# A change to a kernel

A Trainium2 kernel in raw Bass. Each change is traced through the code before it is run; then its result is given, and at the end why.

## The inputs

The reference program's inputs, by name, type and shape:

~~~text
dense_ctx: float32 [2048, 16]
ids: int32 [2048, 40]
tbl_0: float32 [125000, 64]
tbl_1: float32 [1000, 64]
tbl_2: float32 [12500, 64]
tbl_3: float32 [1000, 64]
tbl_4: float32 [125000, 64]
tbl_5: float32 [1250, 64]
tbl_6: float32 [125000, 64]
tbl_7: float32 [1250, 64]
tbl_8: float32 [1000, 64]
tbl_9: float32 [1000, 64]
tbl_10: float32 [1000, 64]
tbl_11: float32 [1000, 64]
tbl_12: float32 [1000, 64]
tbl_13: float32 [1000, 64]
tbl_14: float32 [1000, 64]
tbl_15: float32 [1250, 64]
tbl_16: float32 [1250, 64]
tbl_17: float32 [12500, 64]
tbl_18: float32 [1000, 64]
tbl_19: float32 [1000, 64]
tbl_20: float32 [1250, 64]
tbl_21: float32 [1000, 64]
tbl_22: float32 [1000, 64]
tbl_23: float32 [1250, 64]
tbl_24: float32 [12500, 64]
tbl_25: float32 [12500, 64]
tbl_26: float32 [12500, 64]
tbl_27: float32 [1250, 64]
tbl_28: float32 [1000, 64]
tbl_29: float32 [1000, 64]
tbl_30: float32 [12500, 64]
tbl_31: float32 [1250, 64]
tbl_32: float32 [12500, 64]
tbl_33: float32 [1250, 64]
tbl_34: float32 [1250, 64]
tbl_35: float32 [1250, 64]
tbl_36: float32 [1250, 64]
tbl_37: float32 [1250, 64]
tbl_38: float32 [1250, 64]
tbl_39: float32 [1250, 64]
W_top1: float32 [796, 512]
b_top1: float32 [512]
W_top2: float32 [512, 256]
b_top2: float32 [256]
W_top3: float32 [256, 1]
L0_rec_W: float32 [780, 64, 64]
~~~

## The kernel

This version passes the check below.

~~~python
import concourse.bass as bass
from concourse import mybir
from contextlib import ExitStack
BATCH, FIELDS, DIM = 2048, 40, 64
PAIRS = FIELDS * (FIELDS - 1) // 2
DENSE, H1, H2 = 16, 512, 256
P = 128
CB = 512
CHUNKS = BATCH // CB
SUB = CB // P
T = FIELDS // 2
FT = 4
FF = 2 * FT
ROW_TILES = []
SUMB = 4
PRING = 8
LAG = 2
UBUF = 3
GRING = 4
SLOT = 10
WRING = 5
ZSTEPS = 32
ZTWO = 2
TSTEPS = T // 2
M1, M2 = H1 // P, H2 // P
TOP_GROUPS = M1 + M2 + 1
TRANSPOSE_LEAD = 2
LANDING = 9
FIELD_STEPS = 3.8
def pair(i, j):
    return i * FIELDS - i * (i + 1) // 2 + (j - i - 1)
def make_steps():
    steps, units, n_units = [], [], 0
    for t in range(T):
        cols = [("col", k, t) for k in range(FT if t in ROW_TILES else 0, t)]
        if t in ROW_TILES:
            apart = len(cols) // SUB
            at = n_units
            n_units += FT
            for s in range(SUB):
                steps.append(("row", t, s))
                units.append(at)
                for x in cols[s * apart:(s + 1) * apart if s + 1 < SUB else None]:
                    steps.append(x)
                    units.append(n_units)
                    n_units += 1
        else:
            for x in cols:
                steps.append(x)
                units.append(n_units)
                n_units += 1
        if t % 2:
            steps.append(("half", t - 1))
            units.append(n_units)
            n_units += 1
    return steps, units, n_units
STEPS, UNITS, N_UNITS = make_steps()
N = len(STEPS)
WSLOTS = N_UNITS // SLOT
assert WSLOTS * SLOT == N_UNITS and WSLOTS % WRING == 0
COLUMNS = [n for n, s in enumerate(STEPS) if s[0] != "row"]
ROWS = [n for n, s in enumerate(STEPS) if s[0] == "row"]
BATCHES = len(COLUMNS) // SUMB
assert BATCHES * SUMB == len(COLUMNS)
GROUPS = -(-len(COLUMNS) // ZSTEPS)
GROUP_BATCHES = ZSTEPS // SUMB
ROW_BLOCK = GROUPS if ROWS else None
ZG = GROUPS + (1 if ROWS else 0)
LAST_BLOCK = GROUPS - 1
DENSE_ROW = 96
LASTK = DENSE_ROW + DENSE
H2_BLOCK = 3
def unit_span(n):
    return UNITS[n], UNITS[n] + (FT if STEPS[n][0] == "row" else 1)
for n in range(N):
    lo, hi = unit_span(n)
    assert lo // (WRING * SLOT) == (hi - 1) // (WRING * SLOT)
SLOT_DONE = [max(n for n in range(N) if unit_span(n)[0] < (x + 1) * SLOT and unit_span(n)[1] > x * SLOT)
             for x in range(WSLOTS)]
def z_place(m, h):
    g = m // ZSTEPS
    s = 2 * (m - g * ZSTEPS) + h
    ways = 3 if g == GROUPS - 1 else 4
    return g, s % ways, s // ways
TILES_OF = [z_place(m, h)[:2] for m in range(len(COLUMNS)) for h in (0, 1)]
TOPS = ([(1, m, q, q == ZG - 1) for m in range(M1) for q in range(ZG)] +
        [(2, m, q, q == M1 - 1) for m in range(M2) for q in range(M1)] +
        [(3, 0, q, q == M2 - 1) for q in range(M2)])
def top_group(item):
    layer, m, _, _ = item
    return {1: 0, 2: M1, 3: M1 + M2}[layer] + m
def make_needs():
    needs = {}
    for n, s in enumerate(STEPS):
        for t in ((s[1], s[2]) if s[0] == "col" else (s[1],) if s[0] == "row" else (s[1], s[1] + 1)):
            needs.setdefault(t // 2, n)
    return needs
NEEDS = make_needs()
def issue_step(c, f):
    i, j = f // 4, f % 4
    before = NEEDS[i - 1] if i else NEEDS[i] - 4
    in_time = c * N + before + j * (NEEDS[i] - before) / 4 - (14 if c else 4)
    return max(0, int(min(in_time, FIELD_STEPS * (c * FIELDS + f))))
def make_order():
    out = []
    transposes = []
    for c in range(CHUNKS):
        for i in range(TSTEPS):
            issued = issue_step(c, 4 * i + 3)
            at = max(min(c * N + NEEDS[i] - TRANSPOSE_LEAD, issued + LANDING), c * N - N + 1, i > 0)
            assert at >= issued or not issued
            transposes.append((at, c, i))
    sums = [(c, j) for c in range(CHUNKS) for j in range(BATCHES)]
    tops = []
    turns = []
    for c in range(CHUNKS):
        for n in range(N):
            while transposes and transposes[0][0] <= c * N + n:
                out.append(("transpose",) + transposes.pop(0)[1:])
            out.append(("pairs", c, n))
            if n in ROWS:
                out.append(("reduce", c, n))
                if n == ROWS[-1]:
                    turns.append((c * N + n + LAG, c))
            while turns and turns[0][0] <= c * N + n:
                out.append(("turn", turns.pop(0)[1]))
            while sums and sums[0][0] * N + COLUMNS[sums[0][1] * SUMB + SUMB - 1] + LAG <= c * N + n:
                at, j = sums.pop(0)
                out.append(("sum", at, j))
                if j == BATCHES - 1 or (j + 1) % GROUP_BATCHES == 0:
                    out.append(("copy z", at, j // GROUP_BATCHES))
                if j == BATCHES - 1:
                    tops = [("top", at, x) for x in TOPS]
                elif tops:
                    for _ in range(2 if tops[0][2][0] == 1 else 1):
                        if tops:
                            out.append(tops.pop(0))
    for _, c in turns:
        out.append(("turn", c))
    for at, j in sums:
        out.append(("sum", at, j))
        if j == BATCHES - 1 or (j + 1) % GROUP_BATCHES == 0:
            out.append(("copy z", at, j // GROUP_BATCHES))
    out += [("top", CHUNKS - 1, x) for x in TOPS]
    return out
ORDER = make_order()
USES = [o for o in ORDER if o[0] in ("pairs", "transpose", "turn")]
BUFFER = {o: i % UBUF for i, o in enumerate(USES)}
BEFORE = {o: USES[i - UBUF] if i >= UBUF else None for i, o in enumerate(USES)}
Z_COPIES = [(o[1], o[2] if o[0] == "copy z" else ROW_BLOCK) for o in ORDER if o[0] in ("copy z", "turn")]
Z_COPY = {x: i + 1 for i, x in enumerate(Z_COPIES)}
def pair_tower(nc, ids, tables, w_pairs, dense, w1, b1, w2, b2, w3, y):
    f32 = mybir.dt.float32
    i32, u32 = mybir.dt.int32, mybir.dt.uint32
    ALU = mybir.AluOpType
    ACT = mybir.ActivationFunctionType
    ctx = ExitStack()
    with ctx:
        def sb(name, shape, dt=f32):
            return ctx.enter_context(nc.sbuf_tensor(name, shape, dt))
        def sem(name):
            return ctx.enter_context(nc.semaphore(name))
        weights = sb("weights", [P, WRING * SLOT * P])
        index = sb("index", [P, CHUNKS * SUB * FIELDS], i32)
        first_fields = sb("first_fields", [P, 2, SUB, FF * DIM])
        gathered = sb("gathered", [P, GRING, SUB, P])
        emb = sb("emb", [P, 2 * T, CB])
        prod = sb("prod", [P, PRING, 2, CB])
        row_prod = sb("row_prod", [P, 2, FF * DIM])
        row_sums = sb("row_sums", [P, SUB, P])
        z = sb("z", [P, ZG + ZTWO, CB])
        h1 = sb("h1", [P, M1, CB])
        h2 = z[:, H2_BLOCK:H2_BLOCK + M2, :]
        ysb = sb("ysb", [1, CB])
        w12s = sb("w12s", [P, 2, ZG, P])
        w3s = sb("w3s", [P, M2])
        b1s = sb("b1s", [P, M1])
        b2s = sb("b2s", [P, M2])
        ident = sb("ident", [P, P])
        band = sb("band", [P, 62])
        u = ctx.enter_context(nc.psum_tensor("u", [P, UBUF, 2, CB], f32))
        zacc = ctx.enter_context(nc.psum_tensor("zacc", [P, CB], f32))
        tacc = ctx.enter_context(nc.psum_tensor("tacc", [P, CB], f32))
        index_loaded = sem("index_loaded")
        small_loaded = sem("small_loaded")
        w12_loaded = [sem(f"w12_loaded{i}") for i in (0, 1)]
        dense_loaded = sem("dense_loaded")
        ident_made = sem("ident_made")
        band_made = sem("band_made")
        w_loaded = [sem(f"w_loaded{i}") for i in range(WRING)]
        first_gathered = [sem(f"first_gathered{t}") for t in range(FT)]
        rows_gathered = [sem(f"rows_gathered{i}") for i in range(GRING)]
        rows_transposed = sem("rows_transposed")
        emb_ready = sem("emb_ready")
        rows_reduced = sem("rows_reduced")
        rows_turned = sem("rows_turned")
        u_ready = sem("u_ready")
        prod_ready = sem("prod_ready")
        sums_done = sem("sums_done")
        z_copied = sem("z_copied")
        top_ready = sem("top_ready")
        top_copied = sem("top_copied")
        out_stored = sem("out_stored")
        block = ctx.enter_context(nc.Block())
        def z_block(c, q):
            return z[:, q + (ZG * (c % 2) if q < ZTWO else 0), :]
        def last_accumulator(item):
            return (tacc[:, :], u[:, 0, 0, :], u[:, 0, 1, :])[top_group(item) % 3]
        def accumulator(c, item):
            return tacc[:, :] if c + 1 < CHUNKS else last_accumulator(item)
        def ring_use(c, t):
            return (c * (T - FT) + t - FT) // GRING
        @block.sync
        def _(sp):
            for c in range(CHUNKS):
                for s in range(WSLOTS):
                    if c or s >= WRING:
                        done = c * N + SLOT_DONE[s - WRING] if s >= WRING else (c - 1) * N + SLOT_DONE[s - WRING]
                        sp.wait_ge(u_ready, done + 1)
                    at = s % WRING * SLOT * P
                    sp.dma_start(weights[:, at:at + SLOT * P], w_pairs[s, :, :]).then_inc(w_loaded[s % WRING], 16)
        @block.gpsimd
        def _(pool):
            pool.dma_start(index[:, :], ids).then_inc(index_loaded, 16)
            pool.memset(ident[:, :], 0.0).then_inc(ident_made, 1)
            pool.wait_ge(ident_made, 1)
            pool.affine_select(out=ident[:, :], in_=ident[:, :], compare_op=ALU.not_equal, fill=1.0, base=0,
                               pattern=[[-1, P]], channel_multiplier=1).then_inc(ident_made, 1)
            pool.wait_ge(index_loaded, 16)
            for c in range(CHUNKS):
                for t in range(T):
                    if t < FT:
                        if c >= 2 and ROWS and t == 0:
                            pool.wait_ge(prod_ready, (c - 2) * N + ROWS[-1] + 1)
                        if c >= 2:
                            pool.wait_ge(rows_transposed, (c - 2) * TSTEPS + t // 2 + 1)
                    elif ring_use(c, t):
                        tile = c * (T - FT) + t - FT - GRING
                        pool.wait_ge(rows_transposed,
                                     tile // (T - FT) * TSTEPS + (tile % (T - FT) + FT) // 2 + 1)
                    for e in (0, 1):
                        if issue_step(c, 2 * t + e):
                            pool.wait_ge(prod_ready, issue_step(c, 2 * t + e))
                        for s in range(SUB):
                            col = (c * SUB + s) * FIELDS + 2 * t + e
                            if t < FT:
                                to = first_fields[:, c % 2, s, t * P + e * DIM:t * P + (e + 1) * DIM]
                                done = first_gathered[t]
                            else:
                                to = gathered[:, (t - FT) % GRING, s, e * DIM:(e + 1) * DIM]
                                done = rows_gathered[(t - FT) % GRING]
                            pool.indirect_dma_start(
                                out=to, out_offset=None, in_=tables[2 * t + e],
                                in_offset=bass.IndirectOffsetOnAxis(ap=index[:, col:col + 1].bitcast(u32), axis=0),
                            ).then_inc(done, 16)
        @block.scalar
        def _(act):
            act.dma_start(w3s[:, :], w3).then_inc(small_loaded, 16)
            act.dma_start(b1s[:, :], b1).then_inc(small_loaded, 16)
            act.dma_start(b2s[:, :], b2).then_inc(small_loaded, 16)
            def load_w12(b):
                if b % (M1 + M2) < M1:
                    act.dma_start(w12s[:, b % 2, :, :], w1[:, b % (M1 + M2), :, :]).then_inc(w12_loaded[b % 2], 16)
                else:
                    act.dma_start(w12s[:, b % 2, 0:M1, :], w2[:, b % (M1 + M2) - M1, :, :]
                                  ).then_inc(w12_loaded[b % 2], 16)
            load_w12(0)
            load_w12(1)
            def copy_emb(c, i, o):
                act.wait_ge(rows_transposed, c * TSTEPS + i + 1)
                if c >= 2:
                    act.wait_ge(prod_ready, (c - 1) * N)
                nc.scalar.activation(emb[:, c % 2 * T + 2 * i:c % 2 * T + 2 * i + 2, :], u[:, BUFFER[o], :, :],
                                     ACT.Copy).then_inc(emb_ready, 1)
            def copy_z(c, g):
                act.wait_ge(sums_done, c * BATCHES + min((g + 1) * GROUP_BATCHES, BATCHES))
                free_z(c, g)
                rows = DENSE_ROW if g == LAST_BLOCK else P
                nc.scalar.activation(z_block(c, g)[0:rows, :], zacc[0:rows, :], ACT.Copy).then_inc(z_copied, 1)
                if g == 2:
                    act.dma_start(z[DENSE_ROW:LASTK, LAST_BLOCK, :], dense[:, c * CB:(c + 1) * CB]
                                  ).then_inc(dense_loaded, 16)
            def free_z(c, g):
                if c and g >= ZTWO:
                    act.wait_ge(top_ready, (c - 1) * TOP_GROUPS +
                                (TOP_GROUPS if H2_BLOCK <= g < H2_BLOCK + M2 else M1))
            def copy_turned(c, o):
                act.wait_ge(rows_turned, c + 1)
                free_z(c, ROW_BLOCK)
                nc.scalar.activation(z_block(c, ROW_BLOCK), u[:, BUFFER[o], 0, :], ACT.Copy).then_inc(z_copied, 1)
            def copy_top(c, item):
                layer, m, _, _ = item
                group = top_group(item)
                acc = accumulator(c, item)
                act.wait_ge(top_ready, c * TOP_GROUPS + group + 1)
                if layer == 1:
                    if m == 0:
                        act.wait_ge(small_loaded, 3 * 16)
                    ins = nc.scalar.activation(h1[:, m, :], acc, ACT.Relu, bias=b1s[:, m:m + 1])
                elif layer == 2:
                    ins = nc.scalar.activation(h2[:, m, :], acc, ACT.Relu, bias=b2s[:, m:m + 1])
                else:
                    if c:
                        act.wait_ge(out_stored, c * 16)
                    ins = nc.scalar.activation(ysb[:, :], acc[0:1, :], ACT.Copy)
                ins.then_inc(top_copied, 1)
                if group < M1 + M2 and c * (M1 + M2) + group + 2 < CHUNKS * (M1 + M2):
                    load_w12(c * (M1 + M2) + group + 2)
                if layer == 3:
                    act.wait_ge(top_copied, (c + 1) * TOP_GROUPS)
                    act.dma_start(y[:, c * CB:(c + 1) * CB], ysb[:, :]).then_inc(out_stored, 16)
            for o in ORDER:
                if o[0] == "transpose":
                    copy_emb(o[1], o[2], o)
                elif o[0] == "copy z":
                    copy_z(o[1], o[2])
                elif o[0] == "turn":
                    copy_turned(o[1], o)
                elif o[0] == "top" and o[2][3]:
                    copy_top(o[1], o[2])
            act.wait_ge(out_stored, CHUNKS * 16)
        @block.vector
        def _(dve):
            dve.memset(band[:, :], 0.0).then_inc(band_made, 1)
            dve.wait_ge(band_made, 1)
            dve.memset(band[0:DIM, 30:31], 1.0).then_inc(band_made, 1)
            dve.memset(band[DIM:P, 31:32], 1.0).then_inc(band_made, 1)
            def multiply(c, n, o):
                step = STEPS[n]
                products = u[:, BUFFER[o], :, :]
                base = c % 2 * T
                dve.wait_ge(u_ready, c * N + n + 1)
                if step[0] == "row":
                    s = step[2]
                    x = first_fields[:, c % 2, s:s + 1, :].broadcast_to([P, 2, FF * DIM])
                    r = c * len(ROWS) + ROWS.index(n)
                    if r:
                        dve.wait_ge(rows_reduced, r)
                    if n == ROWS[0]:
                        for t in range(FT):
                            dve.wait_ge(first_gathered[t], (c + 1) * 2 * SUB * 16)
                    nc.vector.tensor_tensor(row_prod[:, :, :], products, x, ALU.mult).then_inc(prod_ready, 1)
                    return
                m = COLUMNS.index(n)
                if c or m >= PRING:
                    dve.wait_ge(sums_done, (c * len(COLUMNS) + m - PRING) // SUMB + 1)
                if step[0] == "half":
                    x = emb[:, base + step[1]:base + step[1] + 2, :]
                    t = step[1] + 1
                else:
                    t = step[2]
                    x = emb[:, base + t:base + t + 1, :].broadcast_to([P, 2, CB])
                dve.wait_ge(emb_ready, c * TSTEPS + t // 2 + 1)
                nc.vector.tensor_tensor(prod[:, (c * len(COLUMNS) + m) % PRING, :, :], products, x, ALU.mult
                                        ).then_inc(prod_ready, 1)
            def reduce_rows(c, n):
                dve.wait_ge(prod_ready, c * N + n + 1)
                if c and n == ROWS[0]:
                    dve.wait_ge(rows_turned, c)
                _, t, s = STEPS[n]
                q = 2 * FF * ROW_TILES.index(t)
                nc.vector.tensor_reduce(row_sums[:, s, q:q + 2 * FF].rearrange("p (h f) -> p h f", h=2),
                                        row_prod[:, :, :].rearrange("p h (f e) -> p h f e", f=FF),
                                        axis=mybir.AxisListType.X, op=ALU.add).then_inc(rows_reduced, 1)
            for o in ORDER:
                if o[0] == "pairs":
                    multiply(o[1], o[2], o)
                elif o[0] == "reduce":
                    reduce_rows(o[1], o[2])
        @block.tensor
        def _(pe):
            def buffer_free(o):
                last = BEFORE[o]
                if last is None:
                    return
                if last[0] == "pairs":
                    pe.wait_ge(prod_ready, last[1] * N + last[2] + 1)
                elif last[0] == "transpose":
                    pe.wait_ge(emb_ready, last[1] * TSTEPS + last[2] + 1)
                else:
                    pe.wait_ge(z_copied, Z_COPY[last[1], ROW_BLOCK])
            def transpose_step(c, i, b):
                for h in (0, 1):
                    t = 2 * i + h
                    if t < FT:
                        pe.wait_ge(first_gathered[t], (c + 1) * 2 * SUB * 16)
                    else:
                        pe.wait_ge(rows_gathered[(t - FT) % GRING], (ring_use(c, t) + 1) * 2 * SUB * 16)
                    for s in range(SUB):
                        x = first_fields[:, c % 2, s, t * P:(t + 1) * P] if t < FT else gathered[:, (t - FT) % GRING, s, :]
                        last = nc.tensor.transpose(u[:, b, h, s * P:(s + 1) * P], x, ident[:, :])
                last.then_inc(rows_transposed, 1)
            seen = set()
            def pair_step(c, n, b):
                step = STEPS[n]
                lo, hi = unit_span(n)
                for s in sorted({lo // SLOT, (hi - 1) // SLOT}):
                    if (c, s) not in seen:
                        seen.add((c, s))
                        pe.wait_ge(w_loaded[s % WRING], (c * (WSLOTS // WRING) + s // WRING + 1) * 16)
                base = c % 2 * T
                t = step[2] if step[0] == "col" else step[1] if step[0] == "row" else step[1] + 1
                if (c, "tile", t // 2) not in seen:
                    seen.add((c, "tile", t // 2))
                    pe.wait_ge(emb_ready, c * TSTEPS + t // 2 + 1)
                w = lo % (WRING * SLOT) * P
                for h in (0, 1):
                    half = slice(h * DIM, (h + 1) * DIM)
                    if step[0] == "row":
                        s = step[2]
                        last = nc.tensor.matmul(u[:, b, h, :], emb[half, base + t, s * P:(s + 1) * P],
                                                weights[half, w:w + FT * P], start=True, stop=True)
                    else:
                        x = emb[half, base + step[1] + (h if step[0] == "half" else 0), :]
                        last = nc.tensor.matmul(u[:, b, h, :], weights[half, w:w + P], x, start=True, stop=True)
                last.then_inc(u_ready, 1)
            def sum_step(c, j):
                pe.wait_ge(prod_ready, c * N + COLUMNS[j * SUMB + SUMB - 1] + 1)
                if j % GROUP_BATCHES == 0:
                    g = j // GROUP_BATCHES
                    if g:
                        pe.wait_ge(z_copied, Z_COPY[c, g - 1])
                    elif c:
                        pe.wait_ge(z_copied, Z_COPY[c - 1, GROUPS - 1])
                for m in range(j * SUMB, (j + 1) * SUMB):
                    for h in (0, 1):
                        g, cg, q = z_place(m, h)
                        last = nc.tensor.matmul(zacc[32 * cg:32 * cg + 32, :], band[:, 30 - 2 * q:62 - 2 * q],
                                                prod[:, (c * len(COLUMNS) + m) % PRING, h, :], start=(q == 0),
                                                stop=(g, cg) not in TILES_OF[2 * m + h + 1:])
                last.then_inc(sums_done, 1)
            def turn_rows(c, b):
                pe.wait_ge(rows_reduced, (c + 1) * len(ROWS))
                for s in range(SUB):
                    last = nc.tensor.transpose(u[:, b, 0, s * P:(s + 1) * P], row_sums[:, s, :], ident[:, :])
                last.then_inc(rows_turned, 1)
            def top_step(c, item):
                layer, m, q, end = item
                acc = accumulator(c, item)
                group = top_group(item)
                if q == 0:
                    if c + 1 < CHUNKS:
                        if c or group:
                            pe.wait_ge(top_copied, c * TOP_GROUPS + group)
                    elif group == 0:
                        pe.wait_ge(top_copied, c * TOP_GROUPS)
                        pe.wait_ge(prod_ready, CHUNKS * N)
                        if ROWS:
                            pe.wait_ge(z_copied, Z_COPY[c, ROW_BLOCK])
                    elif layer == 1:
                        if group == 3:
                            pe.wait_ge(top_copied, c * TOP_GROUPS + 1)
                    elif m == 0:
                        pe.wait_ge(top_copied, c * TOP_GROUPS + group)
                if layer < 3 and q == 0:
                    b = c * (M1 + M2) + group
                    pe.wait_ge(w12_loaded[b % 2], (b // 2 + 1) * 16)
                if layer == 1 and m == 0:
                    pe.wait_ge(z_copied, Z_COPY[c, q])
                    if q == LAST_BLOCK:
                        pe.wait_ge(dense_loaded, (c + 1) * 16)
                if layer == 1:
                    rows = LASTK if q == LAST_BLOCK else P
                    last = nc.tensor.matmul(acc, w12s[0:rows, m % 2, q, :], z_block(c, q)[0:rows, :],
                                            start=(q == 0), stop=end)
                elif layer == 2:
                    last = nc.tensor.matmul(acc, w12s[:, (M1 + m) % 2, q, :], h1[:, q, :], start=(q == 0), stop=end)
                else:
                    if q == 0:
                        pe.wait_ge(small_loaded, 3 * 16)
                    last = nc.tensor.matmul(acc[0:1, :], w3s[:, q:q + 1], h2[:, q, :], start=(q == 0), stop=end)
                if end:
                    last.then_inc(top_ready, 1)
            pe.wait_ge(ident_made, 2)
            pe.wait_ge(band_made, 3)
            for o in ORDER:
                if o[0] in ("pairs", "transpose", "turn"):
                    buffer_free(o)
                if o[0] == "pairs":
                    pair_step(o[1], o[2], BUFFER[o])
                elif o[0] == "transpose":
                    transpose_step(o[1], o[2], BUFFER[o])
                elif o[0] == "sum":
                    sum_step(o[1], o[2])
                elif o[0] == "turn":
                    turn_rows(o[1], BUFFER[o])
                elif o[0] == "top":
                    top_step(o[1], o[2])
def z_rows():
    out = []
    for m, n in enumerate(COLUMNS):
        s = STEPS[n]
        for h in (0, 1):
            g, c, q = z_place(m, h)
            row = g * P + 32 * c + 2 * q
            if s[0] == "half":
                t = s[1] + h
                out.append((row + 1 - h, pair(2 * t, 2 * t + 1)))
            else:
                out += [(row + e, pair(2 * s[1] + h, 2 * s[2] + e)) for e in (0, 1)]
    for r, t in enumerate(ROW_TILES):
        for h in (0, 1):
            out += [(ROW_BLOCK * P + r * 2 * FF + h * FF + f, pair(f, 2 * t + h)) for f in range(FF)]
    assert sorted(p for _, p in out) == list(range(PAIRS))
    return out
def kernel(**inputs):
    import numpy as np
    import concourse.bacc as bacc
    from concourse.bass_utils import run_bass_kernel_spmd
    nc = bacc.Bacc("TRN2", target_bir_lowering=False, num_devices=1)
    arrays = {}
    def given(name, a):
        a = np.ascontiguousarray(a)
        arrays[name] = a
        return nc.dram_tensor(name, a.shape, mybir.dt.from_np(a.dtype), kind="ExternalInput").ap()
    ids = np.asarray(inputs["ids"])
    ids = given("ids", ids.reshape(CHUNKS * SUB, P, FIELDS).transpose(1, 0, 2).reshape(P, -1))
    tables = [given(f"tbl_{f}", np.asarray(inputs[f"tbl_{f}"])) for f in range(FIELDS)]
    w = np.asarray(inputs["L0_rec_W"])
    w_pairs = np.zeros((2, DIM, N_UNITS, P), w.dtype)
    for n, step in enumerate(STEPS):
        at = UNITS[n]
        for h in (0, 1):
            if step[0] == "half":
                t = step[1] + h
                own = w[pair(2 * t, 2 * t + 1)]
                if h == 0:
                    w_pairs[0, :, at, DIM:] = own
                else:
                    w_pairs[1, :, at, :DIM] = own.T
            elif step[0] == "col":
                for e in (0, 1):
                    w_pairs[h, :, at, e * DIM:(e + 1) * DIM] = w[pair(2 * step[1] + h, 2 * step[2] + e)]
            else:
                for f in range(FF):
                    w_pairs[h, :, at + f // 2, f % 2 * DIM:(f % 2 + 1) * DIM] = w[pair(f, 2 * step[1] + h)].T
    w_pairs = given("w_pairs", w_pairs.reshape(P, WSLOTS, SLOT * P).transpose(1, 0, 2))
    top1 = np.asarray(inputs["W_top1"])
    w1 = np.zeros((ZG * P, H1), top1.dtype)
    for row, p in z_rows():
        w1[row] = top1[p]
    w1[LAST_BLOCK * P + DENSE_ROW:LAST_BLOCK * P + LASTK] = top1[PAIRS:]
    w1 = given("w_top1", w1.reshape(ZG, P, M1, P).transpose(1, 2, 0, 3))
    w2 = given("w_top2", np.asarray(inputs["W_top2"]).reshape(M1, P, M2, P).transpose(1, 2, 0, 3))
    w3 = given("w_top3", np.asarray(inputs["W_top3"]).reshape(M2, P).T)
    b1 = given("b_top1", np.asarray(inputs["b_top1"]).reshape(M1, P).T)
    b2 = given("b_top2", np.asarray(inputs["b_top2"]).reshape(M2, P).T)
    dense = given("dense", np.asarray(inputs["dense_ctx"]).T)
    y = nc.dram_tensor("y", (BATCH, 1), mybir.dt.float32, kind="ExternalOutput").ap()
    pair_tower(nc, ids, tables, w_pairs, dense, w1, b1, w2, b2, w3, y.rearrange("b o -> o b"))
    r = run_bass_kernel_spmd(nc, [arrays], core_ids=[0])
    return r.results[0]["y"]
~~~

## The check

Each version is built for the chip and then run in the instruction-level simulator with its race detector on. The run must end, and the outputs must be finite and agree with the reference within bounds. A version can fail by a data race, a semaphore race, a deadlock, NaN or inf, wrong values, a read of memory that it has not written, or a refusal by the build. The simulator fills memory that was never written with NaN and refuses most reads of bytes that still belong to an earlier tile.

## Change 1, to the kernel above

~~~diff
--- before.py
+++ after.py
@@ -11,14 +11,17 @@
 T = FIELDS // 2
 FT = 4
 FF = 2 * FT
-ROW_TILES = []
+ROW_TILES = list(range(FT, T))
+ROW_EVERY = 1.6
+ROW_RING = 3
+REDUCE_LAG = 3
 SUMB = 4
 PRING = 8
 LAG = 2
 UBUF = 3
 GRING = 4
-SLOT = 10
-WRING = 5
+SLOT = 5
+WRING = 7
 ZSTEPS = 32
 ZTWO = 2
 TSTEPS = T // 2
@@ -30,46 +33,50 @@
 def pair(i, j):
     return i * FIELDS - i * (i + 1) // 2 + (j - i - 1)
 def make_steps():
+    columns, present = [], {}
+    for t in range(T):
+        present[t] = len(columns)
+        columns += [("col", k, t) for k in range(FT if t in ROW_TILES else 0, t)]
+        if t % 2:
+            columns.append(("half", t - 1))
+    rows = [("row", t, s) for t in ROW_TILES for s in range(SUB)]
     steps, units, n_units = [], [], 0
-    for t in range(T):
-        cols = [("col", k, t) for k in range(FT if t in ROW_TILES else 0, t)]
-        if t in ROW_TILES:
-            apart = len(cols) // SUB
-            at = n_units
-            n_units += FT
-            for s in range(SUB):
-                steps.append(("row", t, s))
-                units.append(at)
-                for x in cols[s * apart:(s + 1) * apart if s + 1 < SUB else None]:
-                    steps.append(x)
-                    units.append(n_units)
-                    n_units += 1
-        else:
-            for x in cols:
-                steps.append(x)
-                units.append(n_units)
-                n_units += 1
-        if t % 2:
-            steps.append(("half", t - 1))
+    row_units = {}
+    next_row = 0
+    for m in range(len(columns) + 1):
+        while rows and (m == len(columns) or
+                        m >= max(present[rows[0][1]], next_row)):
+            step = rows.pop(0)
+            next_row = max(m, next_row) + ROW_EVERY
+            if step[1] not in row_units:
+                n_units += -n_units % (WRING * SLOT) if n_units % (WRING * SLOT) > WRING * SLOT - FT else 0
+                row_units[step[1]] = n_units
+                n_units += FT
+            steps.append(step)
+            units.append(row_units[step[1]])
+        if m < len(columns):
+            steps.append(columns[m])
             units.append(n_units)
             n_units += 1
+    n_units += -n_units % SLOT
     return steps, units, n_units
 STEPS, UNITS, N_UNITS = make_steps()
 N = len(STEPS)
 WSLOTS = N_UNITS // SLOT
-assert WSLOTS * SLOT == N_UNITS and WSLOTS % WRING == 0
+assert WSLOTS * SLOT == N_UNITS
 COLUMNS = [n for n, s in enumerate(STEPS) if s[0] != "row"]
 ROWS = [n for n, s in enumerate(STEPS) if s[0] == "row"]
 BATCHES = len(COLUMNS) // SUMB
 assert BATCHES * SUMB == len(COLUMNS)
 GROUPS = -(-len(COLUMNS) // ZSTEPS)
 GROUP_BATCHES = ZSTEPS // SUMB
-ROW_BLOCK = GROUPS if ROWS else None
-ZG = GROUPS + (1 if ROWS else 0)
+ROW_BLOCK = GROUPS
+ROW_BLOCKS = len(ROW_TILES) * 2 * FF // P
+ZG = GROUPS + ROW_BLOCKS
 LAST_BLOCK = GROUPS - 1
 DENSE_ROW = 96
 LASTK = DENSE_ROW + DENSE
-H2_BLOCK = 3
+H2_BLOCK = 2
 def unit_span(n):
     return UNITS[n], UNITS[n] + (FT if STEPS[n][0] == "row" else 1)
 for n in range(N):
@@ -77,6 +84,10 @@
     assert lo // (WRING * SLOT) == (hi - 1) // (WRING * SLOT)
 SLOT_DONE = [max(n for n in range(N) if unit_span(n)[0] < (x + 1) * SLOT and unit_span(n)[1] > x * SLOT)
              for x in range(WSLOTS)]
+def w_load(c, s):
+    return c * -(-(WSLOTS - s % WRING) // WRING) + s // WRING + 1
+def w_before(c, s):
+    return (c, s - WRING) if s >= WRING else (c - 1, max(x for x in range(WSLOTS) if x % WRING == s))
 def z_place(m, h):
     g = m // ZSTEPS
     s = 2 * (m - g * ZSTEPS) + h
@@ -112,16 +123,19 @@
             transposes.append((at, c, i))
     sums = [(c, j) for c in range(CHUNKS) for j in range(BATCHES)]
     tops = []
-    turns = []
+    reduces, turns = [], []
     for c in range(CHUNKS):
         for n in range(N):
             while transposes and transposes[0][0] <= c * N + n:
                 out.append(("transpose",) + transposes.pop(0)[1:])
             out.append(("pairs", c, n))
             if n in ROWS:
-                out.append(("reduce", c, n))
-                if n == ROWS[-1]:
-                    turns.append((c * N + n + LAG, c))
+                reduces.append((c * N + n + REDUCE_LAG, c, n))
+            while reduces and reduces[0][0] <= c * N + n:
+                _, at, r = reduces.pop(0)
+                out.append(("reduce", at, r))
+                if r == ROWS[-1]:
+                    turns.append((c * N + n + LAG, at))
             while turns and turns[0][0] <= c * N + n:
                 out.append(("turn", turns.pop(0)[1]))
             while sums and sums[0][0] * N + COLUMNS[sums[0][1] * SUMB + SUMB - 1] + LAG <= c * N + n:
@@ -135,6 +149,10 @@
                     for _ in range(2 if tops[0][2][0] == 1 else 1):
                         if tops:
                             out.append(tops.pop(0))
+    for _, at, r in reduces:
+        out.append(("reduce", at, r))
+        if r == ROWS[-1]:
+            turns.append((0, at))
     for _, c in turns:
         out.append(("turn", c))
     for at, j in sums:
@@ -166,12 +184,12 @@
         gathered = sb("gathered", [P, GRING, SUB, P])
         emb = sb("emb", [P, 2 * T, CB])
         prod = sb("prod", [P, PRING, 2, CB])
-        row_prod = sb("row_prod", [P, 2, FF * DIM])
-        row_sums = sb("row_sums", [P, SUB, P])
+        row_prod = sb("row_prod", [P, ROW_RING, 2, FF * DIM])
+        row_sums = sb("row_sums", [P, SUB, ROW_BLOCKS * P])
         z = sb("z", [P, ZG + ZTWO, CB])
         h1 = sb("h1", [P, M1, CB])
         h2 = z[:, H2_BLOCK:H2_BLOCK + M2, :]
-        ysb = sb("ysb", [1, CB])
+        ysb = h1[0:1, 0, :]
         w12s = sb("w12s", [P, 2, ZG, P])
         w3s = sb("w3s", [P, M2])
         b1s = sb("b1s", [P, M1])
@@ -215,8 +233,8 @@
             for c in range(CHUNKS):
                 for s in range(WSLOTS):
                     if c or s >= WRING:
-                        done = c * N + SLOT_DONE[s - WRING] if s >= WRING else (c - 1) * N + SLOT_DONE[s - WRING]
-                        sp.wait_ge(u_ready, done + 1)
+                        at, last = w_before(c, s)
+                        sp.wait_ge(u_ready, at * N + SLOT_DONE[last] + 1)
                     at = s % WRING * SLOT * P
                     sp.dma_start(weights[:, at:at + SLOT * P], w_pairs[s, :, :]).then_inc(w_loaded[s % WRING], 16)
         @block.gpsimd
@@ -230,7 +248,7 @@
             for c in range(CHUNKS):
                 for t in range(T):
                     if t < FT:
-                        if c >= 2 and ROWS and t == 0:
+                        if c >= 2 and t == 0:
                             pool.wait_ge(prod_ready, (c - 2) * N + ROWS[-1] + 1)
                         if c >= 2:
                             pool.wait_ge(rows_transposed, (c - 2) * TSTEPS + t // 2 + 1)
@@ -287,7 +305,20 @@
             def copy_turned(c, o):
                 act.wait_ge(rows_turned, c + 1)
                 free_z(c, ROW_BLOCK)
-                nc.scalar.activation(z_block(c, ROW_BLOCK), u[:, BUFFER[o], 0, :], ACT.Copy).then_inc(z_copied, 1)
+                nc.scalar.activation(z[:, ROW_BLOCK:ROW_BLOCK + ROW_BLOCKS, :], u[:, BUFFER[o], :, :], ACT.Copy
+                                     ).then_inc(z_copied, 1)
+            def reduce_rows(c, n):
+                act.wait_ge(prod_ready, c * N + n + 1)
+                if c and n == ROWS[0]:
+                    act.wait_ge(rows_turned, c)
+                _, t, s = STEPS[n]
+                slot = (c * len(ROWS) + ROWS.index(n)) % ROW_RING
+                for h in (0, 1):
+                    for f in range(FF):
+                        q = (2 * ROW_TILES.index(t) + h) * FF + f
+                        x = row_prod[:, slot, h, f * DIM:(f + 1) * DIM]
+                        last = nc.scalar.activation(x, x, ACT.Copy, accum_out=row_sums[:, s, q:q + 1])
+                last.then_inc(rows_reduced, 1)
             def copy_top(c, item):
                 layer, m, _, _ = item
                 group = top_group(item)
@@ -296,24 +327,26 @@
                 if layer == 1:
                     if m == 0:
                         act.wait_ge(small_loaded, 3 * 16)
+                        if c:
+                            act.wait_ge(out_stored, c * 16)
                     ins = nc.scalar.activation(h1[:, m, :], acc, ACT.Relu, bias=b1s[:, m:m + 1])
                 elif layer == 2:
                     ins = nc.scalar.activation(h2[:, m, :], acc, ACT.Relu, bias=b2s[:, m:m + 1])
                 else:
-                    if c:
-                        act.wait_ge(out_stored, c * 16)
-                    ins = nc.scalar.activation(ysb[:, :], acc[0:1, :], ACT.Copy)
+                    ins = nc.scalar.activation(ysb, acc[0:1, :], ACT.Copy)
                 ins.then_inc(top_copied, 1)
                 if group < M1 + M2 and c * (M1 + M2) + group + 2 < CHUNKS * (M1 + M2):
                     load_w12(c * (M1 + M2) + group + 2)
                 if layer == 3:
                     act.wait_ge(top_copied, (c + 1) * TOP_GROUPS)
-                    act.dma_start(y[:, c * CB:(c + 1) * CB], ysb[:, :]).then_inc(out_stored, 16)
+                    act.dma_start(y[:, c * CB:(c + 1) * CB], ysb).then_inc(out_stored, 16)
             for o in ORDER:
                 if o[0] == "transpose":
                     copy_emb(o[1], o[2], o)
                 elif o[0] == "copy z":
                     copy_z(o[1], o[2])
+                elif o[0] == "reduce":
+                    reduce_rows(o[1], o[2])
                 elif o[0] == "turn":
                     copy_turned(o[1], o)
                 elif o[0] == "top" and o[2][3]:
@@ -334,12 +367,12 @@
                     s = step[2]
                     x = first_fields[:, c % 2, s:s + 1, :].broadcast_to([P, 2, FF * DIM])
                     r = c * len(ROWS) + ROWS.index(n)
-                    if r:
-                        dve.wait_ge(rows_reduced, r)
+                    if r >= ROW_RING:
+                        dve.wait_ge(rows_reduced, r - ROW_RING + 1)
                     if n == ROWS[0]:
                         for t in range(FT):
                             dve.wait_ge(first_gathered[t], (c + 1) * 2 * SUB * 16)
-                    nc.vector.tensor_tensor(row_prod[:, :, :], products, x, ALU.mult).then_inc(prod_ready, 1)
+                    nc.vector.tensor_tensor(row_prod[:, r % ROW_RING, :, :], products, x, ALU.mult).then_inc(prod_ready, 1)
                     return
                 m = COLUMNS.index(n)
                 if c or m >= PRING:
@@ -353,20 +386,9 @@
                 dve.wait_ge(emb_ready, c * TSTEPS + t // 2 + 1)
                 nc.vector.tensor_tensor(prod[:, (c * len(COLUMNS) + m) % PRING, :, :], products, x, ALU.mult
                                         ).then_inc(prod_ready, 1)
-            def reduce_rows(c, n):
-                dve.wait_ge(prod_ready, c * N + n + 1)
-                if c and n == ROWS[0]:
-                    dve.wait_ge(rows_turned, c)
-                _, t, s = STEPS[n]
-                q = 2 * FF * ROW_TILES.index(t)
-                nc.vector.tensor_reduce(row_sums[:, s, q:q + 2 * FF].rearrange("p (h f) -> p h f", h=2),
-                                        row_prod[:, :, :].rearrange("p h (f e) -> p h f e", f=FF),
-                                        axis=mybir.AxisListType.X, op=ALU.add).then_inc(rows_reduced, 1)
             for o in ORDER:
                 if o[0] == "pairs":
                     multiply(o[1], o[2], o)
-                elif o[0] == "reduce":
-                    reduce_rows(o[1], o[2])
         @block.tensor
         def _(pe):
             def buffer_free(o):
@@ -397,7 +419,7 @@
                 for s in sorted({lo // SLOT, (hi - 1) // SLOT}):
                     if (c, s) not in seen:
                         seen.add((c, s))
-                        pe.wait_ge(w_loaded[s % WRING], (c * (WSLOTS // WRING) + s // WRING + 1) * 16)
+                        pe.wait_ge(w_loaded[s % WRING], w_load(c, s) * 16)
                 base = c % 2 * T
                 t = step[2] if step[0] == "col" else step[1] if step[0] == "row" else step[1] + 1
                 if (c, "tile", t // 2) not in seen:
@@ -431,8 +453,10 @@
                 last.then_inc(sums_done, 1)
             def turn_rows(c, b):
                 pe.wait_ge(rows_reduced, (c + 1) * len(ROWS))
-                for s in range(SUB):
-                    last = nc.tensor.transpose(u[:, b, 0, s * P:(s + 1) * P], row_sums[:, s, :], ident[:, :])
+                for g in range(ROW_BLOCKS):
+                    for s in range(SUB):
+                        last = nc.tensor.transpose(u[:, b, g, s * P:(s + 1) * P],
+                                                   row_sums[:, s, g * P:(g + 1) * P], ident[:, :])
                 last.then_inc(rows_turned, 1)
             def top_step(c, item):
                 layer, m, q, end = item
@@ -445,8 +469,7 @@
                     elif group == 0:
                         pe.wait_ge(top_copied, c * TOP_GROUPS)
                         pe.wait_ge(prod_ready, CHUNKS * N)
-                        if ROWS:
-                            pe.wait_ge(z_copied, Z_COPY[c, ROW_BLOCK])
+                        pe.wait_ge(z_copied, Z_COPY[c, ROW_BLOCK])
                     elif layer == 1:
                         if group == 3:
                             pe.wait_ge(top_copied, c * TOP_GROUPS + 1)
@@ -456,7 +479,7 @@
                     b = c * (M1 + M2) + group
                     pe.wait_ge(w12_loaded[b % 2], (b // 2 + 1) * 16)
                 if layer == 1 and m == 0:
-                    pe.wait_ge(z_copied, Z_COPY[c, q])
+                    pe.wait_ge(z_copied, Z_COPY[c, min(q, ROW_BLOCK)])
                     if q == LAST_BLOCK:
                         pe.wait_ge(dense_loaded, (c + 1) * 16)
                 if layer == 1:
~~~

### Trace

1. Hunks in order.
- Constants: `ROW_TILES` becomes tiles 4..19. `ROW_RING=3`, `REDUCE_LAG=3`, `SLOT=5` and `WRING=7` are set.
- `make_steps`: row steps are spread among the columns and units are padded.
- Blocks: `ROW_BLOCKS`, `ZG` and `H2_BLOCK=2` change.
- Weight ring: `w_load` and `w_before` replace the inline formulas.
- `make_order`: reduces are delayed and a tail loop is added.
- SBUF: `row_prod` and `row_sums` grow, and `ysb` aliases `h1`.
- Pool: the `prod_ready` wait loses its `ROWS` guard.
- Scalar: `copy_turned` copies two blocks, `reduce_rows` moves here, and the `out_stored` wait moves.
- Vector: the row ring wait changes and its reduce is removed.
- Tensor: the weight wait, the two-block turn and the z waits change.

2. Steps by hand.
- `present[4]=8`. After a pop, `next_row = max(m, next_row) + 1.6`, so rows pop at m=8, 10, 12, ..., 134: one row per two columns.
- There are 64 rows and 136 columns, so N=200. Row k sits at n=8+3k, the last at 197; columns 134 and 135 are n=198 and 199.
- Tile t starts at m=8(t-3)-0, that is 8 for t=4 and 128 for t=19. `present[19]=120`, so no tile is held back.
- BATCHES=34, GROUPS=5, ROW_BLOCKS=2, ZG=7, and every divisibility assert holds.

3. Units.
- Columns take 0..7; each tile then takes 4 row units and 8 column units, starting at 8 and 20.
- At 32, 32%35 > 31, so the next start is padded to 35. Later starts are 47, 59, 71, ..., 191, whose residues never pass 27.
- The end, 203, pads to 205, so WSLOTS=41. The same-ring assert holds, and every slot holds a used unit, so `SLOT_DONE` is defined.

4. Does the uneven ring miscount loads? Residues 0..5 have 6 loads a chunk and residue 6 has 5.
- `w_load(1,0)` = ceil(41/7)+0+1 = 7, and `w_load(1,6)` = 5+0+1 = 6. Both are right.
- `w_before(1,0)` gives slot 35 and `w_before(1,6)` gives 34, the true last users of those bytes.
- Slot 3 of the next chunk waits for slot 38, which row 63 releases at n=197. The tensor queue reaches that without the new load. Each reload follows `u_ready` of the reads, so one semaphore never has two loads in flight.

5. SBUF bytes per partition.
- weights 17920, index 2560, first_fields 16384, gathered 8192, emb 81920, prod 32768, row_prod 12288, row_sums 4096, z 18432, h1 8192, w12s 7168, small tensors 32, ident 512, band 248.
- The total is 210712. The Trainium skill's SBUF page gives about 208 KiB usable, so about 2100 bytes remain. The passing version sums to 210200.

6. Row products.
- Vector writes slot r%3 after `rows_reduced >= r-2`, meaning reduces 0..r-3. Scalar reads the same `(c*64+idx) % 3` after `prod_ready >= c*N+n+1`.
- Row 3 (n=17) needs reduce 0, emitted at step 11. Row 63 (197) needs reduce 60, emitted at 191. Across chunks, row 64 (n=8) needs reduce 61, emitted at 194 of the earlier chunk.
- Sixteen activations run and only the last increments. The PSUM page calls the ScalarE queue strict FIFO, so the last one finishes after the others.

7. Is the scalar reduce legal and complete?
- Input and output are the same fp32 SBUF slice `[P,64]`, and `accum_out` is `[P,1]` fp32 in `row_sums`. The activation-table page gives an accumulator summing the fp32 results along the free dim.
- q=(2r+h)*8+f covers 0..255 for all four s, so every `row_sums` byte is written before `turn_rows`, which waits `(c+1)*64`. That it starts anew per instruction rests on the builder; the printed lines do not show it.
- Rewriting in the next chunk waits `rows_turned, c`.

8. Turn.
- For c<3, reduce 63 is emitted at next-chunk n=0; sum 33 and copy z 4 at n=1; turn at n=2; the first tops follow sum 0 at n=5.
- The turn writes `u[:,b,g,...]` for g=0,1, one bank each. Scalar copies both to `z[:,5:7]`, one `z_copied`. `min(q, ROW_BLOCK)` makes q=6 wait on key 5.
- In `z_rows`, row 640+16r+8h+f matches q, so weights and sums align.
- For c=3, reduce 63 falls to the tail loop, then the turn, then sum 33. `Z_COPY` follows ORDER, and each q waits on its own entry.

9. Does `H2_BLOCK=2` deadlock?
- TOPS has 28+8+2=38 items: layer 1 uses sums 0..13, layer 2 sums 14..21, layer 3 sums 22 and 23.
- At j=23 the order is sum, `copy z(c+1,2)`, then the last top item. The copy's `free_z` waits for all 7 `top_ready`, yet the seventh comes from that later item.
- On the tensor queue that item directly follows sum 23, and with q=1 it has no wait. The q=0 item waited for group 5's copy, emitted earlier on scalar. So the seventh arrives and scalar proceeds. The margin is a single item.

10. h2 and dense.
- h2 overlays z blocks 2 and 3, last read by layer 1 before layer 2's `top_ready`; refills of 2 and 3 wait for layer 3.
- The dense load at g==2 follows that same wait, and copy z 4 writes only rows 0..95, so nothing overlaps rows 96..111.
- Block 4 keeps 16 sums in 3 ways, rows below 96. `z[:,5:7]` is apart from the second copies at 7 and 8.

11. `ysb` in `h1`.
- Layer 3's copy waits for the last `top_ready`, after layer 2's reads of h1. The store waits `top_copied (c+1)*7`.
- The next chunk's m=0 write waits `out_stored c*16`, which closes the reuse before block 0 is overwritten. The view is `[1,512]`, as before.

12. Gathers.
- NEEDS is 0, 2, 8, 12, 21, 36, 57, 84, 117, 156.
- c=0, pair 9: issued 142, transpose at 151. c=1, pair 0: issued 163, at 172. c=2, pair 0: issued 315, at 324. c=3, pair 9: at 613, needed 756. Positions rise and satisfy `at >= issued`.
- The new row reader of `first_fields` is guarded by `prod_ready (c-2)*N+198`. Vector's `first_gathered` wait at step 408 precedes chunk 3's gathers at 456, so no later increment can satisfy it.

13. Product ring: column m waits for batch (m-8)//4, whose last column is at most m-5, with its sum emitted at least three steps earlier. Chunk boundaries stay aligned, since 136 divides by 4.

14. Last tops: group 0 waits for all 800 products and the turned copy before `u` buffer 0 serves as accumulator. Accumulators keep their own banks.

15. Weighing: no order, index or space fault was found. The riskiest access is `copy z(c+1,2)` over h2, closed by `act.wait_ge(top_ready, ...)` with the unwaited last top item. The residue of doubt lies in `accum_out` behaviour and the margin of about 2100 bytes. The forecast is a pass.

Verdict before the run: it passes the check (chance of passing: 84 in 100).

### Result

The version passed the check. It also gave the right result on a Trainium2 chip.

## Why change 1 passed

A near version failed with a data race:

~~~text
RaceCondition: Single-core race (core 0)
WRITE(z) without proper synchronization with prior op READ(z) which is PE instruction #1394, but this WRITE is only synchronized with PE instructions through #1393. The current op is SDMA packets on HWDGE queue of Activation (qActDynamicHW) engines 0,1,2,3,4,5,6,7,8,9,10,11,12,13,14,15 (#12 on engine 0).
Prior Instruction I-12091 :  PE Matmult out=[dt.float32@tacc_set:[[512, 1], [1, 512]]] in=[dt.float32@z_set+2048:[[4608, 128], [1, 512]], dt.float32@w3s_set+1:[[2, 128], [1, 1]]] start_tensor_calc=False stop_tensor_calc=True tile_size=(128, 32) tile_position=(0, 0)  update:S[top_ready]++1
[cut]
~~~

From that version to this one:

~~~diff
--- before.py
+++ after.py
@@ -43,8 +43,10 @@
     steps, units, n_units = [], [], 0
     row_units = {}
+    next_row = 0
     for m in range(len(columns) + 1):
         while rows and (m == len(columns) or
-                        m >= max(present[rows[0][1]], ROW_EVERY * (len(ROW_TILES) * SUB - len(rows)))):
+                        m >= max(present[rows[0][1]], next_row)):
             step = rows.pop(0)
+            next_row = max(m, next_row) + ROW_EVERY
             if step[1] not in row_units:
                 n_units += -n_units % (WRING * SLOT) if n_units % (WRING * SLOT) > WRING * SLOT - FT else 0
@@ -75,5 +77,5 @@
 DENSE_ROW = 96
 LASTK = DENSE_ROW + DENSE
-H2_BLOCK = 3
+H2_BLOCK = 2
 def unit_span(n):
     return UNITS[n], UNITS[n] + (FT if STEPS[n][0] == "row" else 1)
~~~

The easiest break was the dense load into z block 4. `copy_z` issues it from the Activation queue at `g == 2`, behind the `sums_done` wait for batch 23 and `free_z(c, 2)`; of these only `free_z(c, 2)` can hold it back from the previous chunk's last top matmul, which follows sum 23.

In the near version `H2_BLOCK = 3`, so `h2` is z blocks 3 and 4 and `LAST_BLOCK` is 4. `free_z` at g=2 then waits only for M1 top groups, while the dense load overwrites rows 96..111 of `h2[:, 1, :]`. The message names that read: `z_set+2048` is block 4 (2048/512), `w3s_set+1` is layer 3 with q=1. The DMA is ordered through #1393, likely the last matmul of sum 23, which `sums_done` covers; #1394 is the top item right after it.

`H2_BLOCK = 2` moves `h2` to blocks 2 and 3. Block 4 is then last read by layer 1, and g=2 falls in `H2_BLOCK <= g < H2_BLOCK + M2`, so the dense load also waits for all `TOP_GROUPS`.

The kernel before the change had `H2_BLOCK = 3` safely: 200 columns gave 7 groups, so dense went to block 6, outside `h2`.

The deciding rule is in code and message: a DMA write must wait for another engine's last read of the same bytes. The pacing line with `next_row` leaves column order alone; either edit alone was not run.

The trace in hindsight. The forecast was right. Step 10 decided it: it puts `h2` on blocks 2 and 3 and sees that the dense load follows the layer 3 wait; step 9 shows that this wait does not deadlock. Neither asks what `H2_BLOCK = 3` would have done.

One slip, in step 8: "each q waits on its own entry". By `min(q, ROW_BLOCK)`, q=5 and q=6 share the entry of block 5, as that step had said earlier. The other counts hold on recount: 136 columns, N=200, 41 slots, 210712 bytes, 38 top items.

Step 7 left the accumulator's fresh start per instruction to the builder; the correct values in the simulator and on the chip settle it here. The accepted build settles the margin of about 2100 bytes.

To carry over. When a change shrinks the number of column groups in a buffer that a second tensor overlays, recompute which block each index now names, and check that a load issued under one block's wait also waits for the last reader of the block it actually writes.
